# A change to a kernel

A Trainium2 kernel in raw Bass. Each change is traced through the code before it is run; then its result is given, and at the end why.

## The inputs

From the reference program:

~~~python
kernel_name = 'mk_xattn_ffn_d1_seqx_r2_4c7ecb'
~~~

The reference program's inputs, by name, type and shape:

~~~text
x: float32 [16, 512, 512]
ctx_1024: float32 [16, 77, 512]
L0_xattn_w_sim: float32 [1536]
L0_xattn_b_sim: float32 [1]
L0_xattn_W_qv: float32 [2048, 512]
L0_xattn_b_qv: float32 [512]
L0_ffn_W1: float32 [512, 2048]
L0_ffn_b1: float32 [2048]
L0_ffn_quantum_phases: float32 [2048]
L0_ffn_quantum_weights_real: float32 [2048]
L0_ffn_quantum_weights_imag: float32 [2048]
L0_ffn_W2: float32 [2048, 512]
L0_ffn_b2: float32 [512]
~~~

## The kernel

This version passes the check below. Parts that the changes do not touch are left out, as marked.

~~~python
from contextlib import ExitStack
import numpy as np
import concourse.bass as bass
from concourse import mybir
ALU = mybir.AluOpType
ACT = mybir.ActivationFunctionType
AX = mybir.AxisListType
F32 = mybir.dt.float32
F32R = mybir.dt.float32r
P = 128
TWO_PI = 2 * np.pi
TURN = 1 / TWO_PI
# ... lines 13 to 19 left out
def xattn_ffn(nc, x, ctx_rows, w_sim, b_sim, W_qv, b_qv, W1, b1, theta, w_real, w_imag, W2, b2, out):
    B, R, D = x.shape
    J = ctx_rows.shape[1]
    F = W1.shape[1]
    C = D // P
    RT = R // P
    FT = F // P
    CR = 112
    CN = B * J // CR
    JA = P - J
    JB = 2 * J - JA
    LATE = 4
# ... lines 32 to 34 left out
    NA = 10
# ... lines 36 to 38 left out
    assert R == 512 and D == 512 and CN * CR == B * J and (CN - LATE) % 2 == 1 and FT % 4 == 0 and B % 2 == 0
# ... lines 40 to 47 left out
    w2x_dram = nc.dram_tensor("w2x_dram", [FT, P, 2, D], F32).ap()
    wqx_dram = nc.dram_tensor("wqx_dram", [C, P, 2, D], F32).ap()
    g_dram = nc.dram_tensor("g_dram", [P, C, B * J], F32).ap()
    hqw_dram = nc.dram_tensor("hqw_dram", [B * J, D], F32).ap()
    v_dram = nc.dram_tensor("v_dram", [B * J, 1], F32).ap()
    with ExitStack() as ctx:
        def sb(name, shape, dt=F32):
            return ctx.enter_context(nc.sbuf_tensor(name, shape, dt))
        def psum(name, shape):
            return ctx.enter_context(nc.psum_tensor(name, shape, F32))
        def sem(name):
            return ctx.enter_context(nc.semaphore(name))
        acc = psum("acc", [P, RT, D])
        hid = psum("hid", [P, 2, R])
        mis = psum("mis", [P, 2, 512])
        w1_raw = sb("w1_raw", [P, 2, C, P])
        w1s = sb("w1s", [P, NW1, 2, C, P], F32R)
        w_raw = sb("w_raw", [P, 2, D])
        ws = sb("ws", [P, NW2, 2, D], F32R)
        w0_sb = sb("w0_sb", [P, C, D])
        w3_sb = sb("w3_sb", [P, C, D])
        T = sb("T", [P, 2, 2, C, R], F32R)
        X = sb("X", [P, 2, RT, D])
        xin1 = sb("xin1", [P, RT, D])
        xin = sb("xin", [P, 2, D])
        h2 = sb("h2", [P, 2, R])
        ph = sb("ph", [P, 2, R])
        kk = sb("kk", [P, R])
        act = sb("act", [P, 4, 2, R], F32R)
# ... lines 77 to 83 stand in the diff
        simt = tmp_w[0:J]
        g_raw = tmp_w[:, 0:C * J]
        prob = sb("prob", [P, RT, J])
        at_s = sb("at_s", [P, 2, R], F32R)
# ... lines 88 to 92 left out
        hqs = sb("hqs", [P, 2, D], F32R)
        hqw = sb("hqw", [P, 2, D], F32R)
# ... lines 95 to 126 left out
        s_const = sem("s_const"); s_w03 = sem("s_w03"); s_ident0 = sem("s_ident0")
        s_ident = sem("s_ident"); s_chain = sem("s_chain"); s_args = sem("s_args"); s_trig = sem("s_trig")
        s_mhalf = sem("s_mhalf"); s_cols = sem("s_cols"); s_w1q_raw = sem("s_w1q_raw")
        s_w1q_hi = sem("s_w1q_hi"); s_w1q_lo = sem("s_w1q_lo")
        c_raw = [sem(f"c_raw{i}") for i in range(2)]; c_vr = sem("c_vr"); c_v = sem("c_v")
        c_stored = [sem(f"c_stored{i}") for i in range(2)]
        p_stored = [sem(f"p_stored{i}") for i in range(2)]
        c_tr = sem("c_tr"); c_thi = sem("c_thi"); c_tlo = sem("c_tlo")
        c_ga = sem("c_ga"); c_gd = sem("c_gd"); c_mm = sem("c_mm"); c_out = sem("c_out")
        w_raw_in = [sem(f"w_raw_in{i}") for i in range(2)]; w1_raw_in = [sem(f"w1_raw_in{i}") for i in range(2)]
        w_in = [sem(f"w_in{i}") for i in range(NW2)]; w_st = [sem(f"w_st{i}") for i in range(NW2)]
        w1_in = [sem(f"w1_in{i}") for i in range(NW1)]; w1_st = [sem(f"w1_st{i}") for i in range(NW1)]
        w_hi = sem("w_hi"); w_lo = sem("w_lo")
        w1_hi = sem("w1_hi"); w1_lo = sem("w1_lo")
        hid_done = sem("hid_done"); t_done = sem("t_done"); h2_done = sem("h2_done"); k_done = sem("k_done")
        r_done = sem("r_done"); s_done = sem("s_done"); q_done = sem("q_done")
        act_hi = sem("act_hi"); act_lo = sem("act_lo"); ffn2_done = sem("ffn2_done")
        last_sum = sem("last_sum")
        a_evac = sem("a_evac"); b_evac = sem("b_evac"); out_stored = sem("out_stored")
        ctx_in = sem("ctx_in"); xin_in = sem("xin_in"); x_in = sem("x_in")
        ctx_hi = sem("ctx_hi"); g_lo = sem("g_lo"); hq_lo = sem("hq_lo")
        st1 = sem("st1"); mo1 = sem("mo1"); rs1 = sem("rs1"); xn1 = sem("xn1"); tr1 = sem("tr1")
        t1_hi = sem("t1_hi"); t1_lo = sem("t1_lo"); sim_done = sem("sim_done"); simt_done = sem("simt_done")
        simr_done = sem("simr_done"); rmax_done = sem("rmax_done"); shift_done = sem("shift_done")
        exp_done = sem("exp_done"); rsum_done = sem("rsum_done"); rrec_done = sem("rrec_done")
        prob_done = sem("prob_done"); mbc_done = sem("mbc_done"); gmax_done = sem("gmax_done")
        ebc_done = sem("ebc_done"); erec_done = sem("erec_done"); at_done = sem("at_done")
        split_hi = sem("split_hi"); split_lo = sem("split_lo"); at_out = sem("at_out")
        hqh_done = sem("hqh_done"); full_done = sem("full_done")
        hbr_done = sem("hbr_done"); hb_done = sem("hb_done")
# ... lines 157 to 163 stand in the diff
            if isinstance(count, int) and count <= 0:
                return
            eng.wait_ge(s, count)
        FIRST = NA - LAG
# ... lines 168 to 170 left out
        SPLITS.update({NA - 2: [FIRST], NA - 1: [FIRST + 1], NA: [FIRST + 2, FIRST + 3, FIRST + 4],
                       NA + 1: [FIRST + 5, FIRST + 6], NA + 2: [FIRST + 7, FIRST + 8], NA + 3: [FIRST + 9, FIRST + 10],
                       NA + 4: [FIRST + 11], NA + 5: [FIRST + 12]})
# ... lines 174 to 179 left out
        def place_w2(f, whole):
            return f if whole or f < FIRST else f + C
# ... lines 182 to 185 left out
        def eaten_at(p, last):
            if last or p < FIRST:
                return p + LAG
            if p < FIRST + C:
                return NA
            return max(p - C + LAG, NA + 2)
# ... lines 192 to 200 left out
        def wait_left(eng, b, p, last):
            q = p - 5
            if q < 0:
                if isinstance(b, int) and b == 0:
# ... lines 205 to 233 left out
        def single_step(step, s):
            step(s, s // 2, s % 2)
# ... lines 236 to 238 left out
        c_product = [X[0:CR, 1, q] for q in range(2)]
# ... lines 240 to 242 left out
        def _(sp):
# ... lines 244 to 246 left out
            def xin_load(n):
                sp.wait_ge(tr1, RT * n)
                sp.dma_start(xin1[:], x_rows[n]).then_inc(xin_in, 16)
            def x_load(n, par):
                need(sp, out_stored, 16 * (n - 1))
                sp.dma_start(X[:, par], x_rows[bass.ds(n, 1)].rearrange("b p t d -> (b p) t d")
                             ).then_inc(x_in, 16)
            def rows_in(s, q):
                need(sp, c_vr, s - 1)
                need(sp, c_tr, s - 1)
                sp.dma_start(c_rows[q], ctx_flat[bass.ds(s * CR, CR), :]).then_inc(c_raw[q], 16)
# ... lines 258 to 265 left out
            for dst, src in consts:
                sp.dma_start(dst, src).then_inc(s_const, 16)
            def product_out(s, q):
                sp.wait_ge(c_out, s + 1)
                sp.dma_start(hqw_dram[bass.ds(s * CR, CR), :], c_product[q]).then_inc(p_stored[q], 16)
            def rows_step(s, i, q):
# ... lines 272 to 276 left out
                sp.dma_start(v_dram[rows, :], vsum[0:CR, q:q + 1]).then_inc(c_stored[q], 16)
# ... lines 278 to 328 left out
            sp.wait_ge(p_stored[0], 16)
# ... lines 330 to 342 left out
            def attention_first():
# ... lines 344 to 346 left out
                for q in range(2):
                    sp.wait_ge(c_stored[q], 16 * 2 * ((CN + 1 - q) // 2))
                    sp.wait_ge(p_stored[q], 16 * ((CN + 1 - q) // 2))
            def body(b, par, first, last):
                n, pn = b + 1, 1 - par
# ... lines 352 to 375 left out
            def rest():
                for t in range(RT):
                    sp.wait_ge(b_evac, RT * (B - 1) + t + 1)
                    sp.dma_start(out_rows[B - 1, :, t], X[:, (B - 1) % 2, t]).then_inc(out_stored, 16)
# ... lines 380 to 382 left out
        def _(pe):
            def three(dst, w_hi, w_lo, m_hi, m_lo, start, stop, done=None):
# ... lines 385 to 387 left out
                if done is not None:
                    mm.then_inc(done, 1)
            def stacked(dst, w, m, start, stop, done=None):
                pe.matmul(dst, w(P, 0), m(P, 0), start=start, stop=False)
                mm = pe.matmul(dst, w(JB, 1), m(JB, 1), start=False, stop=stop)
                if done is not None:
                    mm.then_inc(done, 1)
            def turn_vectors():
                pe.wait_ge(s_const, 160)
                pe.transpose(hid[:, 0, 0:NV], tmp_w[0:NV, 0:P], ident[0:NV, 0:NV]).then_inc(s_cols, 1)
# ... lines 398 to 406 left out
            def turn_and_multiply(s, i, q):
# ... lines 408 to 412 left out
                if not (isinstance(s, int) and s < 2):
                    pe.wait_ge(c_out, s - 1)
                for c in range(C):
                    hq = c_turned[q][:, :, c * CR:(c + 1) * CR]
                    w = w1q[:, :, c]
                    three(hid[0:CR, q], hq[:, 0], hq[:, 1], w[:, 0], w[:, 1], c == 0, c == C - 1,
                          c_mm if c == C - 1 else None)
            def w1_ready(b, f):
                if isinstance(b, int) and b == 0:
# ... lines 422 to 424 left out
            def tile_ready(b, p):
                if isinstance(b, int) and b == 0:
# ... lines 427 to 429 left out
            def hidden(b, f, par):
                g = FT * b + f
                w1_ready(b, f)
                need(pe, h2_done, g - 1)
                if f == 0:
                    pe.wait_ge(t2_lo, RT * (b + 1))
                w = w1s[:, f % NW1]
                for c in range(C):
                    three(hid[:, f % 2], w[:, 0, c], w[:, 1, c], T[:, par, 0, c], T[:, par, 1, c],
                          c == 0, c == C - 1, hid_done if c == C - 1 else None)
            def second(b, f, whole, ready=False):
                g = FT * b + f
                pe.wait_ge(act_lo, g + 1)
                p = place_w2(f, whole)
# ... lines 444 to 446 left out
                begins = f == 0 or (f == NA - 3 and not whole)
                ends = f == FT - 1 or (f == NA - 4 and not whole)
                for t in range(RT):
                    if f == 0:
                        need(pe, b_evac, RT * (b - 1) + t + 1)
                    if f == NA - 3 and not whole:
                        pe.wait_ge(x2_done, RT * (b + 1) + t + 1)
                    a = act[:, f % 4, :, t * P:(t + 1) * P]
                    if f == FT - 1 and whole:
                        done = last_sum
                    else:
                        done = ffn2_done if t == RT - 1 else None
                    three(acc[:, t], a[:, 0], a[:, 1], w[:, 0], w[:, 1], begins, ends, done)
# ... lines 460 to 465 stand in the diff
            def tr_first(n, t):
                transpose_rows(n, t, xin1[:, t], xn1, tr1, (t2_lo, RT * n - 2 + t + 1) if t < 2 else (t1_lo, RT * n + t - 1))
            def tr_second(n, t):
                transpose_rows(n, t, xin[:, t % 2], xn2, tr2, (prt_done, C * n + 3 + t) if t < 2 else (t2_lo, RT * n + t - 1))
# ... lines 470 to 475 stand in the diff
                          c == 0, c == C - 1, sim_done if c == C - 1 else None)
            def sim_rows(n):
                pe.wait_ge(simt_done, n + 1)
                for t in range(RT):
                    tr = pe.transpose(mis[:, 1, t * J:(t + 1) * J], simt[:, t * P:(t + 1) * P], ident[0:J, 0:J])
                tr.then_inc(simr_done, 1)
            def spread_max(n):
                pe.wait_ge(rmax_done, n + 1)
                for t in range(RT):
                    tr = pe.transpose(mis[:, 0, t * P:(t + 1) * P], rmax[:, t:t + 1].to_broadcast([P, P]), ident[:])
                tr.then_inc(mbc_done, 1)
            def prob_turn(n):
                pe.wait_ge(split_lo, 2 * (n + 1))
                pe.wait_ge(ebc_done, n + 1)
                for t in range(RT):
                    rows = slice(t * P, (t + 1) * P)
                    pe.transpose(mis[:, 1, rows], split_prob[:, t, 0:P].bitcast(F32), ident[:])
                    tr = pe.transpose(mis[0:JB, 0, rows], split_prob[:, t, 2 * J:2 * J + JB].bitcast(F32), ident[:])
                tr.then_inc(at_done, 1)
            def hq_hat(n, c):
                if c == 0:
                    pe.wait_ge(at_out, 2 * (n + 1))
                    pe.wait_ge(hq_lo, 2 * (n + 1))
                if c >= 2:
                    pe.wait_ge(prt_done, C * n + c - 1)
                stacked(mis[:, c % 2], lambda k, a: hqs[0:k, a, c * P:(c + 1) * P], lambda k, a: at_s[0:k, a],
                        True, True, hqh_done)
            def products(n, par, first):
# ... lines 504 to 509 left out
                for c in range(C):
                    pe.wait_ge(w0_lo, C * n + c + 1)
                    for t in range(RT):
                        a = T[:, par, :, c, t * P:(t + 1) * P]
# ... lines 514 to 522 left out
            def product_tile(n, c, t):
                if t == 0:
                    pe.wait_ge(pr_lo, C * n + c + 1)
                    if isinstance(n, int) and n == 0:
# ... lines 527 to 530 left out
                w = ws[:, c if isinstance(n, int) and n == 0 else slot_of(FIRST + c)]
# ... lines 532 to 540 left out
            def attention_first():
                for s in range(CN - LATE, CN - 2):
                    single_step(turn_and_multiply, s)
                sim(0, 0)
                single_step(turn_and_multiply, CN - 2)
                sim_rows(0)
                spread_max(0)
                single_step(turn_and_multiply, CN - 1)
                prob_turn(0)
                hq_hat(0, 0)
                pe.wait_ge(c_gd, 2 * CN)
                pe.wait_ge(c_out, CN)
# ... lines 553 to 555 left out
            def body(b, par, first, last):
                n, pn = b + 1, 1 - par
                for f in range(FT):
                    if f == 3 and not last:
# ... lines 560 to 569 stand in the diff
                    if f == 1 and not last:
                        tr_first(n, 2)
                        tr_first(n, 3)
                    if f == 3 and not last:
                        sim_rows(n)
                    if f == NA - 1 and not last:
                        hq_hat(n, 0)
                    if f == NA and not last:
                        hidden(b, f + 1, par)
                        products(n, pn, False)
                        continue
                    if f == NA + 1 and not last:
                        continue
                    if f == NA + 2 and not last:
                        second(b, NA - LAG, False)
                        second(b, NA - LAG + 1, False)
# ... lines 586 to 591 left out
                    if f == NA + 3:
                        tr_second(n, 0)
                        tr_second(n, 1)
                    if f == NA + 4:
# ... lines 596 to 605 left out
        def _(sc):
            def turned_high(n, t, par, ready, done):
                sc.wait_ge(ready, RT * n + t + 1)
                nc.scalar.copy(T[:, par, 0, :, t * P:(t + 1) * P],
                               mis[:, t % 2].rearrange("p (c r) -> p c r", c=C)).then_inc(done, 1)
            for c in range(C):
# ... lines 612 to 623 stand in the diff
                nc.scalar.copy(c_turned[q][:, 0], acc[:, q, 0:C * CR]).then_inc(c_thi, 1)
                need(sc, c_stored[q], 32 * i)
                for c in range(2):
# ... lines 627 to 634 stand in the diff
                sc.wait_ge(ctx_in, 128 * (n + 1))
                need(sc, att_done, RT * n)
                nc.scalar.copy(gs[:, 0], g_raw).then_inc(ctx_hi, 1)
            def context_high(n):
                for raw, tail, dst in ((hq_raw, hq_tail, hqs), (hqw_raw, hqw_tail, hqw)):
                    nc.scalar.copy(dst[:, 0], raw).then_inc(ctx_hi, 1)
                    nc.scalar.copy(dst[TAIL:JB, 1], tail[TAIL:JB]).then_inc(ctx_hi, 1)
            def tile_high(p):
                s = slot_of(p)
                sc.wait_ge(w_raw_in[p % 2], 16 * (C // 2 + p // 2 + 1))
                wait_left(sc, 0, p, False)
                need(sc, w_st[s], 16 * (p // NW2))
                nc.scalar.copy(ws[:, s, 0], w_raw[:, p % 2]).then_inc(w_hi, 1)
            def w1_high(f):
                s = f % NW1
                sc.wait_ge(w1_raw_in[f % 2], 16 * (f // 2 + 1))
                need(sc, hid_done, f - NW1 + 1)
                need(sc, w1_st[s], 16 * (f // NW1))
                nc.scalar.copy(w1s[:, s, 0], w1_raw[:, f % 2]).then_inc(w1_hi, 1)
            def phase_and_hidden(b, f):
                g = FT * b + f
                sc.wait_ge(hid_done, g + 1)
                need(sc, q_done, g - 1)
                nc.scalar.activation(ph[:, f % 2], hid[:, f % 2], ACT.Identity, bias=hbias[:, f:f + 1],
                                     scale=HSCALE).then_inc(t_done, 1)
                need(sc, act_lo, g - 1)
                nc.scalar.activation(h2[:, f % 2], hid[:, f % 2], ACT.Identity, bias=b1c[:, f:f + 1],
                                     scale=1.0).then_inc(h2_done, 1)
            def relu_high(g, f):
                sc.wait_ge(q_done, g + 1)
                need(sc, ffn2_done, g - 3)
                nc.scalar.activation(act[:, f % 4, 0], h2[:, f % 2], ACT.Relu).then_inc(act_hi, 1)
            def sine(b, f):
                sc.wait_ge(r_done, FT * b + f + 1)
                nc.scalar.activation(ph[:, f % 2], ph[:, f % 2], ACT.Sin, scale=TWO_PI_BELOW).then_inc(s_done, 1)
            def sim_bias(n):
                sc.wait_ge(sim_done, n + 1)
                nc.scalar.activation(simt[:], mis[0:J, 0], ACT.Identity, bias=vj[0:J], scale=1.0
                                     ).then_inc(simt_done, 1)
            def exponentials(n):
                sc.wait_ge(shift_done, n + 1)
                nc.scalar.activation(prob[:], prob[:], ACT.Exp).then_inc(exp_done, 1)
                sc.wait_ge(gmax_done, n + 1)
                nc.scalar.activation(e_bc[:], mis[:, 0], ACT.Exp, bias=gmax[:], scale=1.0, accum_out=esum[:]
                                     ).then_inc(ebc_done, 1)
            def prob_high(n):
                sc.wait_ge(prob_done, n + 1)
                nc.scalar.copy(split_high[0], prob[:]).then_inc(split_hi, 1)
                nc.scalar.copy(split_high[1], prob[:]).then_inc(split_hi, 1)
            def stack_out(n):
                sc.wait_ge(at_done, n + 1)
                need(sc, att_done, RT * n)
                nc.scalar.copy(at_s[:, 0], mis[:, 1]).then_inc(at_out, 1)
            def w0_high(n, c):
                sc.wait_ge(w0t_done, C * n + c + 1)
                nc.scalar.copy(w0s[:, c % 2, 0], tmp_w[:]).then_inc(w0_hi, 1)
            def pr_high(n, c):
                sc.wait_ge(prt_done, C * n + c + 1)
                nc.scalar.copy(prs[:, c % 2, 0], full[:, c]).then_inc(pr_hi, 1)
            def attention_first():
                for s in range(CN - LATE, CN - 2):
# ... lines 696 to 701 stand in the diff
                sim_bias(0)
# ... lines 703 to 709 stand in the diff
                    pr_high(0, c)
                    if c == 1:
                        sc.wait_ge(s_args, 1)
# ... lines 713 to 715 left out
                for t in range(RT):
                    turned_high(0, t, 0, tr2, t2_hi)
            def body(b, par, first, last):
# ... lines 719 to 738 stand in the diff
                    if f == NA + 1 and first:
                        for p in splits(f, last):
                            tile_high(p)
# ... lines 742 to 745 left out
                        continue
                    if f == 1:
                        g_high(n)
# ... lines 749 to 761 stand in the diff
                        turned_high(n, 1, pn, tr2, t2_hi)
                    if f == NA + 4:
                        turned_high(n, 2, pn, tr2, t2_hi)
                        turned_high(n, 3, pn, tr2, t2_hi)
                    if f not in (NA, NA + 1) and first:
# ... lines 767 to 770 left out
            batches(sc, attention_first, body, rest)
        @block.vector
        def _(ve):
# ... lines 774 to 780 left out
            def stats_first(n, t):
                if n == 0:
                    ve.wait_ge(x_in, 16)
                    ve.bn_stats(st_x[:, t], X[:, 0, t]).then_inc(st1, 1)
                else:
                    ve.wait_ge(xin_in, 16 * n)
                    ve.wait_ge(xn1, RT * n)
                    ve.bn_stats(st_x[:, t], xin1[:, t]).then_inc(st1, 1)
            def norm_first(n, t):
                ve.wait_ge(rs1, n + 1)
                ve.tensor_scalar(xin1[:, t], X[:, 0, t] if n == 0 else xin1[:, t], mv_x[:, t, 1:2],
                                 rstd_x[:, t:t + 1], ALU.subtract, ALU.mult).then_inc(xn1, 1)
            def turned_low(n, t, par, high_done, done):
                ve.wait_ge(high_done, RT * n + t + 1)
                low(T[:, par, 1, :, t * P:(t + 1) * P], mis[:, t % 2].rearrange("p (c r) -> p c r", c=C),
                    T[:, par, 0, :, t * P:(t + 1) * P]).then_inc(done, 1)
            def phases():
                link(ve.tensor_scalar(kth[:], phase[:], float(TURN), ROUND, ALU.mult, ALU.add))
                link(ve.tensor_scalar(kth[:], kth[:], -ROUND, None, ALU.add))
                for part in (TP1, TP2, TP3):
                    link(ve.scalar_tensor_tensor(out=phase[:], in0=kth[:], scalar=-part, in1=phase[:],
                                                 op0=ALU.mult, op1=ALU.add))
# ... lines 803 to 805 left out
                link(ve.tensor_scalar(arg[:, 1], arg[:, 1], -1.0, float(np.pi / 2), ALU.mult, ALU.add))
                ve.tensor_scalar(kth[:], b1c[:], HSCALE, None, ALU.mult).then_inc(s_args, 1)
                ve.wait_ge(s_args, 1)
                link(ve.scalar_tensor_tensor(out=hbias[:], in0=phase[:], scalar=float(TURN), in1=kth[:],
                                             op0=ALU.mult, op1=ALU.add))
# ... lines 811 to 813 left out
                link(ve.tensor_tensor(camp[:], camp[:], kth[:], ALU.add))
# ... lines 815 to 817 left out
                stats_first(0, t)
            norm_first(0, 0)
            norm_first(0, 1)
            for c in range(C):
                ve.wait_ge(s_w1q_hi, c + 1)
                low(w1q[:, 1, c], w1q_raw[:, c], w1q[:, 0, c]).then_inc(s_w1q_lo, 1)
            turned_low(0, 0, 0, t1_hi, t1_lo)
            turned_low(0, 1, 0, t1_hi, t1_lo)
            ve.wait_ge(s_cols, 1)
# ... lines 827 to 832 stand in the diff
                ve.tensor_tensor_reduce(out=kk[0:CR], in0=c_rows[q], in1=e_bc[0:CR], scale=1.0, scalar=0.0,
                                        op0=ALU.mult, op1=ALU.add, accum_out=vraw[0:CR, q:q + 1]
                                        ).then_inc(c_vr, 1)
                ve.wait_ge(c_ga, 2 * (s + 1))
                low(c_turned[q][:, 1], acc[:, q, 0:C * CR], c_turned[q][:, 0]).then_inc(c_tlo, 1)
                need(ve, c_stored[q], 32 * i)
                ve.wait_ge(c_vr, s + 1)
                ve.tensor_tensor(vsum[0:CR, q:q + 1], vraw[0:CR, q:q + 1], bsim[0:CR], ALU.add).then_inc(c_v, 1)
# ... lines 841 to 846 stand in the diff
                ve.scalar_tensor_tensor(out=h2[:, f % 2], in0=ph[:, f % 2], scalar=camp[:, f:f + 1],
                                        in1=h2[:, f % 2], op0=ALU.mult, op1=ALU.add).then_inc(q_done, 1)
            def reduce_phase(b, f):
                g = FT * b + f
                ve.wait_ge(t_done, g + 1)
                need(ve, r_done, g)
                ve.tensor_scalar(kk[:], ph[:, f % 2], ROUND, -ROUND, ALU.add, ALU.add).then_inc(k_done, 1)
# ... lines 854 to 860 left out
            def g_low(n):
                ve.wait_ge(ctx_hi, 5 * n + 1)
                low(gs[:, 1], g_raw, gs[:, 0]).then_inc(g_lo, 1)
            def row_max(n):
                ve.wait_ge(simr_done, n + 1)
                s = mis[:, 1, 0:RT * J].rearrange("p (t j) -> p t j", t=RT)
                ve.tensor_reduce(rmax[:], s, AX.X, ALU.max).then_inc(rmax_done, 1)
                ve.wait_ge(rmax_done, n + 1)
                ve.tensor_tensor(prob[:], s, rmax[:].unsqueeze(2).to_broadcast([P, RT, J]), ALU.subtract
                                 ).then_inc(shift_done, 1)
            def probabilities(n):
                ve.wait_ge(mbc_done, n + 1)
                ve.tensor_reduce(gmax[:], mis[:, 0], AX.X, ALU.max, negate=True).then_inc(gmax_done, 1)
                ve.wait_ge(exp_done, n + 1)
                ve.tensor_reduce(rsum[:], prob[:], AX.X, ALU.add).then_inc(rsum_done, 1)
# ... lines 876 to 878 left out
                ve.tensor_tensor(prob[:], prob[:], rrec[:].unsqueeze(2).to_broadcast([P, RT, J]), ALU.mult
# ... lines 880 to 882 left out
            def prob_low(n):
                ve.wait_ge(split_hi, 2 * n + 2)
                low(split_prob[:, :, J:2 * J], prob[:], split_high[0]).then_inc(split_lo, 1)
                low(split_prob[:, :, 3 * J:2 * J + JB], prob[:, :, JA:J], split_high[0][:, :, JA:J]
                    ).then_inc(split_lo, 1)
            def second_stack_out(n):
                ve.wait_ge(at_done, n + 1)
# ... lines 890 to 896 stand in the diff
                                            ).then_inc(hbr_done, 1)
                if C - 1 not in chunks:
                    return
# ... lines 900 to 902 left out
            def w0_chunk(n, c):
                if c == 0:
                    ve.wait_ge(hb_done, n + 1)
                need(ve, w0_lo, C * n + c)
                ve.scalar_tensor_tensor(out=tmp_w[:], in0=w3_sb[:, c], scalar=hb[:, c:c + 1], in1=w0_sb[:, c],
                                        op0=ALU.mult, op1=ALU.add).then_inc(w0t_done, 1)
            def w0_low(n, c):
                ve.wait_ge(w0_hi, C * n + c + 1)
                low(w0s[:, c % 2, 1], tmp_w[:], w0s[:, c % 2, 0]).then_inc(w0_lo, 1)
            def pr_chunk(n, c):
                ve.wait_ge(hqh_done, C * n + c + 1)
                ve.tensor_tensor(full[:, c], mis[:, c % 2], full[:, c], ALU.mult).then_inc(prt_done, 1)
            def chunk_low(n, c):
                ve.wait_ge(pr_hi, C * n + c + 1)
                low(prs[:, c % 2, 1], full[:, c], prs[:, c % 2, 0]).then_inc(pr_lo, 1)
            def chunk(n, c):
                if c >= 2:
                    ve.wait_ge(chunk_done, (C - 1) * n + c - 1)
                w0_chunk(n, c)
                pr_chunk(n, c)
                w0_low(n, c)
                chunk_low(n, c)
# ... lines 925 to 931 stand in the diff
                    ve.wait_ge(x2_done, RT * n + t + 1)
                    ve.bn_stats(st[:, t], X[:, par, t]).then_inc(st2, 1)
            def norm_second(n, par, t):
                ve.wait_ge(rs2, t // 2 + 1 if isinstance(n, int) and n == 0 else n + 2)
                if t >= 2:
# ... lines 937 to 950 stand in the diff
                for t in range(RT):
                    if whole:
                        ve.wait_ge(last_sum, t + 1)
                    evacuate(par, t, b_evac)
            def attention_first():
                for s in range(CN - LATE, CN - 2):
                    single_step(low_parts, s)
                    if s - (CN - LATE) < 2:
                        turned_low(0, s - (CN - LATE) + 2, 0, t1_hi, t1_lo)
                g_low(0)
                single_step(low_parts, CN - 2)
                single_step(low_parts, CN - 1)
# ... lines 963 to 968 stand in the diff
                second_stack_out(0)
                row_mean(0, range(C // 2, C))
                ve.wait_ge(s_w03, 32)
                for c in range(C):
                    chunk(0, c)
# ... lines 974 to 977 left out
                attention_and_stats(0, 0)
                for t in range(RT):
                    norm_second(0, 0, t)
# ... lines 981 to 992 stand in the diff
                    if f == 2 and not last:
                        turned_low(n, 2, pn, t1_hi, t1_lo)
                        turned_low(n, 3, pn, t1_hi, t1_lo)
                        g_low(n)
                    if f == 4 and not last:
# ... lines 998 to 1007 stand in the diff
                    if f == NA + 4 and not last:
                        norm_second(n, pn, 2)
                        norm_second(n, pn, 3)
                    reduce_phase(b, f)
                    if f > 0 or not first:
                        sine_term(g - 1, (f - 1) % FT)
# ... lines 1014 to 1037 stand in the diff
                        turned_low(n, 1, pn, t2_hi, t2_lo)
                    if f == NA + 4:
                        turned_low(n, 2, pn, t2_hi, t2_lo)
                        turned_low(n, 3, pn, t2_hi, t2_lo)
# ... lines 1042 to 1048 left out
        def _(po):
# ... lines 1050 to 1055 left out
            po.memset(mscale[:, :, 2:3], 1.0 / D).then_inc(s_mhalf, 1)
# ... lines 1057 to 1086 left out
            def moments(s, m, d, v, r, t0, t1, stats_done, stats_count, step, count, done):
                po.wait_ge(stats_done, stats_count)
                halves = s[:, t0:t1].rearrange("p t (h k) -> p t h k", h=2)
                po.tensor_tensor(m[:, t0:t1], halves[:, :, 0], halves[:, :, 1], ALU.add).then_inc(step, 1)
                po.tensor_tensor(d[:, t0:t1], halves[:, :, 0, 1], halves[:, :, 1, 1], ALU.subtract).then_inc(step, 1)
                po.wait_ge(step, count - 3)
                po.tensor_tensor(m[:, t0:t1], m[:, t0:t1], mscale[:, t0:t1], ALU.mult).then_inc(step, 1)
                po.tensor_tensor(d[:, t0:t1], d[:, t0:t1], d[:, t0:t1], ALU.mult).then_inc(step, 1)
                po.wait_ge(step, count - 1)
                po.tensor_tensor(d[:, t0:t1], d[:, t0:t1], quarter[:, t0:t1], ALU.mult).then_inc(step, 1)
                po.wait_ge(step, count)
                po.tensor_tensor(v[:, t0:t1], m[:, t0:t1, 2], d[:, t0:t1], ALU.add).then_inc(step, 1)
                po.wait_ge(step, count + 1)
                po.tensor_tensor(v[:, t0:t1], v[:, t0:t1], eps_t[:, t0:t1], ALU.add).then_inc(step, 1)
                po.wait_ge(step, count + 2)
                po.tensor_tensor(r[:, t0:t1], v[:, t0:t1], mhalf[:, t0:t1], ALU.pow).then_inc(done, 1)
            def deviation_first(n):
                moments(st_x, mv_x, dev_x, vareps_x, rstd_x, 0, RT, st1, RT * (n + 1), mo1, 7 * n + 5, rs1)
            def deviation_second(n):
# ... lines 1106 to 1119 stand in the diff
                po.wait_ge(w_hi, c + 1)
                po.tensor_tensor(ws[:, c, 1], w_raw[:, c % 2], ws[:, c, 0].bitcast(F32), ALU.subtract
                                 ).then_inc(w_lo, 1)
            def tile_low(p):
                po.wait_ge(w_hi, count_of(0, p) + 1)
                slot = ws[:, slot_of(p)]
                po.tensor_tensor(slot[:, 1], w_raw[:, p % 2], slot[:, 0].bitcast(F32), ALU.subtract
                                 ).then_inc(w_lo, 1)
            def context_low(n):
# ... lines 1129 to 1166 stand in the diff
                        for p in splits(f, last):
                            tile_low(p)
                    weights(b, f, first, last)
                    if last:
                        continue
                    if f == 2:
# ... lines 1173 to 1186 stand in the diff
                    for s in range(NW1):
                        po.wait_ge(w1_st[s], 16 * (FT // NW1))
            batches(po, attention_first, body, lambda: None)
_INS = ['x', 'ctx_1024', 'L0_xattn_w_sim', 'L0_xattn_b_sim', 'L0_xattn_W_qv', 'L0_xattn_b_qv', 'L0_ffn_W1', 'L0_ffn_b1',
# ... lines 1191 to 1207 left out
~~~

## The check

Each version is built for the chip and then run in the instruction-level simulator with its race detector on. The run must end, and the outputs must be finite and agree with the reference within bounds. A version can fail by a data race, a semaphore race, a deadlock, NaN or inf, wrong values, a read of memory that it has not written, or a refusal by the build. The simulator fills memory that was never written with NaN and refuses most reads of bytes that still belong to an earlier tile.

## Change 1, to the kernel above

~~~diff
--- before.py
+++ after.py
@@ -77,7 +77,8 @@
         prs = sb("prs", [P, 2, 2, R], F32R)
         w0s = sb("w0s", [P, 2, 2, D], F32R)
         full = sb("full", [P, C, R])
-        hq_raw, hqw_raw, hq_tail, hqw_tail = (full[:, c] for c in range(4))
+        ctx_raw = sb("ctx_raw", [P, 4, D])
+        hq_raw, hqw_raw, hq_tail, hqw_tail = (ctx_raw[:, c] for c in range(4))
         tmp_w = sb("tmp_w", [P, D])
         bqv_bc = sb("bqv_bc", [P, D])
         b2_bc = sb("b2_bc", [P, D])
@@ -157,7 +158,7 @@
         w0t_done = sem("w0t_done"); w0_hi = sem("w0_hi"); w0_lo = sem("w0_lo")
         prt_done = sem("prt_done"); pr_hi = sem("pr_hi"); pr_lo = sem("pr_lo")
         chunk_done = sem("chunk_done"); att_done = sem("att_done")
-        xb_done = sem("xb_done"); x2_done = sem("x2_done"); xb2_done = sem("xb2_done")
+        x2_done = sem("x2_done"); xb2_done = sem("xb2_done")
         st2 = sem("st2"); mo2 = sem("mo2"); rs2 = sem("rs2"); xn2 = sem("xn2"); tr2 = sem("tr2")
         t2_hi = sem("t2_hi"); t2_lo = sem("t2_lo")
         def need(eng, s, count):
@@ -460,6 +461,8 @@
             def transpose_rows(n, t, rows, ready, done, left):
                 pe.wait_ge(ready, RT * n + t + 1)
                 need(pe, *left)
+                if done is tr1 and t >= 2:
+                    pe.wait_ge(full_done, RT * n + t - 1)
                 for c in range(C):
                     tr = pe.transpose(mis[:, t % 2, c * P:(c + 1) * P], rows[:, c * P:(c + 1) * P], ident[:])
                 tr.then_inc(done, 1)
@@ -470,6 +473,7 @@
             def sim(n, par):
                 pe.wait_ge(g_lo, n + 1)
                 pe.wait_ge(t1_lo, RT * (n + 1))
+                pe.wait_ge(full_done, RT * (n + 1))
                 for c in range(C):
                     g = gs[:, :, c * J:(c + 1) * J]
                     three(mis[0:J, 0], g[:, 0], g[:, 1], T[:, par, 0, c], T[:, par, 1, c],
@@ -560,10 +564,10 @@
                         sim(n, pn)
                     if f == 5 and not last:
                         spread_max(n)
+                    if f != NA + 1 or last:
+                        hidden(b, f, par)
                     if f == 8 and not last:
                         prob_turn(n)
-                    if f != NA + 1 or last:
-                        hidden(b, f, par)
                     if f == 0 and not last:
                         tr_first(n, 0)
                         tr_first(n, 1)
@@ -612,12 +616,11 @@
                 if c == 0:
                     sc.wait_ge(s_w1q_raw, 16)
                 nc.scalar.copy(w1q[:, 0, c], w1q_raw[:, c]).then_inc(s_w1q_hi, 1)
-            turned_high(0, 0, 0, tr1, t1_hi)
-            turned_high(0, 1, 0, tr1, t1_hi)
-            def product_copy(s, i, q):
-                sc.wait_ge(c_mm, s + 1)
-                need(sc, p_stored[q], 16 * i)
-                nc.scalar.copy(c_product[q], hid[0:CR, q]).then_inc(c_out, 1)
+            def full_copy(n, t):
+                if t == 0:
+                    need(sc, pr_lo, C * n)
+                nc.scalar.copy(full[:, :, t * P:(t + 1) * P], mis[:, t % 2].rearrange("p (c r) -> p c r", c=C)
+                               ).then_inc(full_done, 1)
             def high_parts(s, i, q):
                 sc.wait_ge(c_tr, s + 1)
                 need(sc, c_mm, s - 1)
@@ -627,8 +630,9 @@
                     nc.scalar.activation(c_gfull[q][:, c * CR:(c + 1) * CR], acc[:, q, c * CR:(c + 1) * CR],
                                          ACT.Identity, bias=w1c[:, c:c + 1], scale=w3c[:, c:c + 1]
                                          ).then_inc(c_ga, 1)
-                if not (isinstance(s, int) and s == 0):
-                    product_copy(s - 1, i + q - 1, 1 - q)
+            for t in range(2):
+                turned_high(0, t, 0, tr1, t1_hi)
+                full_copy(0, t)
             sc.wait_ge(s_chain, 1)
             context_steps(sc, high_parts)
             def g_high(n):
@@ -696,6 +700,7 @@
                     single_step(high_parts, s)
                     if s - (CN - LATE) < 2:
                         turned_high(0, s - (CN - LATE) + 2, 0, tr1, t1_hi)
+                        full_copy(0, s - (CN - LATE) + 2)
                 g_high(0)
                 single_step(high_parts, CN - 2)
                 context_high(0)
@@ -703,7 +708,6 @@
                 single_step(high_parts, CN - 1)
                 exponentials(0)
                 prob_high(0)
-                single_step(product_copy, CN - 1)
                 stack_out(0)
                 for c in range(C):
                     w0_high(0, c)
@@ -719,20 +723,22 @@
                 n, pn = b + 1, 1 - par
                 for f in range(FT):
                     g = FT * b + f
-                    if f == 1 and not last:
-                        turned_high(n, 0, pn, tr1, t1_hi)
-                        turned_high(n, 1, pn, tr1, t1_hi)
-                    if f == 2 and not last:
-                        turned_high(n, 2, pn, tr1, t1_hi)
-                        turned_high(n, 3, pn, tr1, t1_hi)
+                    if f in (1, 2) and not last:
+                        for t in (2 * f - 2, 2 * f - 1):
+                            turned_high(n, t, pn, tr1, t1_hi)
+                        for t in (2 * f - 2, 2 * f - 1):
+                            full_copy(n, t)
                     if f == 3 and not last:
                         sim_bias(n)
                     if f == 5 and not last:
                         exponentials(n)
                     if f == 6 and not last:
                         prob_high(n)
-                    if f == 8 and not last:
+                    if f == NA - 1 and not last:
+                        w0_high(n, 0)
                         stack_out(n)
+                    if f == NA and not last:
+                        w0_high(n, 1)
                     phase_and_hidden(b, f)
                     if first and f < FT - 2:
                         w1_high(f + 2)
@@ -749,13 +755,13 @@
                     if f == 2:
                         context_high(n)
                     if f == NA - 1:
-                        w0_high(n, 0)
                         pr_high(n, 0)
                     if f == NA:
                         for c in range(1, C):
                             if first:
                                 tile_high(SPLITS[NA][c - 1])
-                            w0_high(n, c)
+                            if c >= 2:
+                                w0_high(n, c)
                             pr_high(n, c)
                     if f == NA + 3:
                         turned_high(n, 0, pn, tr2, t2_hi)
@@ -827,6 +833,10 @@
             link(ve.tensor_copy(cols[:], hid[:, 0, 0:NV]))
             norm_first(0, 2)
             norm_first(0, 3)
+            def product_add(s, i, q):
+                ve.wait_ge(c_mm, s + 1)
+                need(ve, p_stored[q], 16 * i)
+                ve.tensor_tensor(c_product[q], hid[0:CR, q], bqv_bc[0:CR], ALU.add).then_inc(c_out, 1)
             def low_parts(s, i, q):
                 ve.wait_ge(c_raw[q], 16 * i + 16)
                 need(ve, c_vr, s)
@@ -841,6 +851,9 @@
                 for c in range(2, C):
                     ve.tensor_scalar(c_gfull[q][:, c * CR:(c + 1) * CR], acc[:, q, c * CR:(c + 1) * CR],
                                      w3c[:, c:c + 1], w1c[:, c:c + 1], ALU.mult, ALU.add).then_inc(c_gd, 1)
+                if not (isinstance(s, int) and s == 0):
+                    product_add(s - 1, i + q - 1, 1 - q)
+            ve.wait_ge(s_const, 160)
             context_steps(ve, low_parts)
             def sine_term(g, f):
                 ve.wait_ge(s_done, g + 1)
@@ -890,7 +903,7 @@
                 ve.tensor_copy(at_s[0:JB, 1], mis[0:JB, 0]).then_inc(at_out, 1)
             def row_mean(n, chunks=range(C)):
                 for c in chunks:
-                    ve.wait_ge(full_done, C * n + c + 1)
+                    ve.wait_ge(full_done, RT * (n + 1))
                     need(ve, w0_lo if c == 0 else hbr_done, C * n + c)
                     ve.tensor_tensor_reduce(out=tmp_w[:], in0=full[:, c], in1=e_bc[:], scale=1.0, scalar=0.0,
                                             op0=ALU.mult, op1=ALU.add, accum_out=hb_raw[:, c:c + 1]
@@ -925,7 +938,7 @@
             def evacuate(par, t, done):
                 ve.tensor_tensor(X[:, par, t], X[:, par, t], acc[:, t], ALU.add).then_inc(done, 1)
             def attention_and_stats(n, par):
-                ve.wait_ge(xb_done, n + 1)
+                ve.wait_ge(x_in, 16 * (n + 1))
                 for t in range(RT):
                     ve.wait_ge(att_done, RT * n + t + 1)
                     evacuate(par, t, x2_done)
@@ -937,14 +950,17 @@
                     ve.wait_ge(tr2, RT * n + t - 1)
                 ve.tensor_scalar(xin[:, t % 2], X[:, par, t], mv[:, t, 1:2], rstd[:, t:t + 1],
                                  ALU.subtract, ALU.mult).then_inc(xn2, 1)
+            def add_b2(n, par, t):
+                ve.wait_ge(x2_done, RT * n + t + 1)
+                ve.tensor_tensor(X[:, par, t], X[:, par, t], b2_bc[:], ALU.add).then_inc(xb2_done, 1)
             def add_first_part(b, par):
-                ve.wait_ge(xb2_done, 2 * (b + 1))
+                ve.wait_ge(xb2_done, RT * (b + 1))
                 ve.wait_ge(ffn2_done, FT * b + NA - LAG)
                 for t in range(RT):
                     evacuate(par, t, a_evac)
             def add_last_part(b, par, whole):
                 if whole:
-                    ve.wait_ge(xb2_done, 2 * (b + 1))
+                    ve.wait_ge(xb2_done, RT * (b + 1))
                 else:
                     ve.wait_ge(ffn2_done, FT * (b + 1))
                     ve.wait_ge(a_evac, RT * (b + 1))
@@ -963,6 +979,7 @@
                 row_max(0)
                 probabilities(0)
                 prob_low(0)
+                single_step(product_add, CN - 1)
                 for t in range(RT):
                     stats_first(1, t)
                 row_mean(0, range(0, C // 2))
@@ -981,12 +998,18 @@
                     if t >= 1:
                         turned_low(0, t - 1, 0, t2_hi, t2_lo)
                 turned_low(0, RT - 1, 0, t2_hi, t2_lo)
+                add_b2(0, 0, 0)
+                add_b2(0, 0, 1)
             def body(b, par, first, last):
                 n, pn = b + 1, 1 - par
                 for f in range(FT):
                     g = FT * b + f
+                    if f == NA - 1 and not last:
+                        w0_low(n, 0)
+                        second_stack_out(n)
                     if f == NA and not last:
-                        add_first_part(b, par)
+                        w0_low(n, 1)
+                        chunk_low(n, 0)
                     if f == 1 and not last:
                         turned_low(n, 0, pn, t1_hi, t1_lo)
                         turned_low(n, 1, pn, t1_hi, t1_lo)
@@ -998,10 +1021,6 @@
                         row_max(n)
                     if f == 5 and not last:
                         probabilities(n)
-                    if f == 7 and not last:
-                        prob_low(n)
-                    if f == 8 and not last:
-                        second_stack_out(n)
                     if f == NA + 3 and not last:
                         norm_second(n, pn, 0)
                         norm_second(n, pn, 1)
@@ -1014,24 +1033,37 @@
                         relu_low(g - 1, (f - 1) % FT)
                     if f == 2 and not first:
                         add_last_part(b - 1, pn, False)
+                    if f == 0:
+                        add_b2(b, par, 2)
+                        add_b2(b, par, 3)
                     if last:
                         continue
+                    if f == FT - 1:
+                        add_b2(n, pn, 0)
+                        add_b2(n, pn, 1)
                     if f == NA + 1:
                         attention_and_stats(n, pn)
                     if f == 3 and n + 1 < B:
                         for t in range(RT):
                             stats_first(n + 1, t)
                     if f == 6:
+                        prob_low(n)
                         row_mean(n, range(0, C // 2))
                     if f == 7:
                         row_mean(n, range(C // 2, C))
                     if f == 8 and n + 1 < B:
                         for t in range(RT):
                             norm_first(n + 1, t)
+                    if f == NA - 2:
+                        w0_chunk(n, 0)
                     if f == NA - 1:
-                        chunk(n, 0)
+                        add_first_part(b, par)
+                        pr_chunk(n, 0)
+                        w0_chunk(n, 1)
                     if f == NA:
-                        for c in range(1, C):
+                        pr_chunk(n, 1)
+                        chunk_low(n, 1)
+                        for c in range(2, C):
                             chunk(n, c)
                     if f == NA + 3:
                         turned_low(n, 0, pn, t2_hi, t2_lo)
@@ -1106,14 +1138,6 @@
                 moments(st, mv, dev, vareps, rstd, 0, RT, st2, RT * (n + 1), mo2, 7 * (n + 1) + 5, rs2)
             def deviation_second_half(half):
                 moments(st, mv, dev, vareps, rstd, 2 * half, 2 * half + 2, st2, 2 * half + 2, mo2, 7 * half + 5, rs2)
-            def whole(n, c, par):
-                if c == 0:
-                    need(po, pr_lo, C * n)
-                    po.wait_ge(t1_lo, RT * (n + 1))
-                    po.wait_ge(g_lo, n + 1)
-                    po.wait_ge(hq_lo, 2 * (n + 1))
-                po.tensor_tensor(full[:, c], T[:, par, 0, c].bitcast(F32), T[:, par, 1, c].bitcast(F32), ALU.add
-                                 ).then_inc(full_done, 1)
             def first_tile(c):
                 po.wait_ge(w_raw_in[c % 2], 16 * (c // 2 + 1))
                 po.tensor_tensor(ws[:, c, 0], w_raw[:, c % 2], ones[:].to_broadcast([P, D]), ALU.mult).then_inc(w_hi, 1)
@@ -1129,38 +1153,20 @@
                 po.wait_ge(ctx_hi, 5 * (n + 1))
                 for raw, dst in ((hq_raw, hqs), (hqw_raw, hqw)):
                     po.tensor_tensor(dst[0:J, 1], raw[0:J], dst[0:J, 0].bitcast(F32), ALU.subtract).then_inc(hq_lo, 1)
-            def add_bqv(n, par):
-                po.wait_ge(x_in, 16 * (n + 1))
-                if isinstance(n, int) and n == 0:
-                    po.wait_ge(s_const, 160)
-                    po.wait_ge(xn1, RT)
-                po.tensor_tensor(X[:, par], X[:, par], bqv_bc[:].unsqueeze(1).to_broadcast([P, RT, D]), ALU.add
-                                 ).then_inc(xb_done, 1)
-            def add_b2(n, par, t0, t1):
-                if t0 == 0:
-                    po.wait_ge(xn2, RT * (n + 1))
-                po.tensor_tensor(X[:, par, t0:t1], X[:, par, t0:t1],
-                                 b2_bc[:].unsqueeze(1).to_broadcast([P, t1 - t0, D]), ALU.add).then_inc(xb2_done, 1)
             deviation_first(0)
             for c in range(C):
                 first_tile(c)
-            add_bqv(0, 0)
             def attention_first():
                 context_low(0)
-                for c in range(C):
-                    whole(0, c, 0)
                 w1_low(0)
                 w1_low(1)
                 deviation_first(1)
                 deviation_second_half(0)
                 deviation_second_half(1)
-                add_b2(0, 0, 0, 2)
             def body(b, par, first, last):
                 n, pn = b + 1, 1 - par
                 for f in range(FT):
                     g = FT * b + f
-                    if f == 0:
-                        add_b2(b, par, 2, RT)
                     if first and f < FT - 2:
                         w1_low(f + 2)
                     if first:
@@ -1173,14 +1179,8 @@
                         context_low(n)
                     if f == 4 and n + 1 < B:
                         deviation_first(n + 1)
-                    if 3 <= f < 3 + C:
-                        whole(n, f - 3, pn)
-                    if f == NA:
-                        add_bqv(n, pn)
                     if f == NA + 1:
                         deviation_second(n)
-                    if f == NA + 4:
-                        add_b2(n, pn, 0, 2)
                 if first:
                     for s in range(NW2):
                         po.wait_ge(w_st[s], 16 * (STREAM // NW2))
~~~

### Trace

1. Hunks in order.
- `ctx_raw` [P,4,D] replaces `full` behind `hq_raw`, `hqw_raw` and both tails: 4·512·4 = 8 KiB per partition.
- `xb_done` is dropped.
- PE `transpose_rows` (tr1, t≥2) and `sim` gain `full_done` waits on `mis`; `prob_turn` moves after `hidden`.
- ACT: `product_copy` goes; `full_copy` reads `mis[:, t % 2]`, writes `full` and increments `full_done`. `w0_high` and `stack_out` move to f = 9 and 10.
- DVE: `product_add` (`hid` + `bqv_bc` into `X[0:CR,1,q]`, `c_out`); `row_mean` waits `full_done` RT(n+1); `attention_and_stats` waits `x_in`; `add_b2` is per t; chunk steps are spread over f = 8..10.
- Pool: `whole`, `add_bqv` and `add_b2` are removed.

2. Space. NW1, NW2 and several buffers are left out, so the total cannot be formed; the increase is 8 KiB.

3. `ctx_raw` reuse. Its readers are ACT `context_high` and Pool `context_low`. The SP load's wait is left out. A wait that freed `full` (`pr_lo`) would also cover them, since `hq_hat` waits `hq_lo` 2(n+1), and `hqh_done`, `pr_chunk` and `pr_lo` follow.

4. bqv moved. Is it arithmetically the same? `prob` is multiplied by `rrec`, so its rows sum to one, and adding bqv to every `hqw` row adds bqv to each output row. The product lines using `hqw` are left out. `tensor_tensor` has one PSUM input (`hid`) and an SBUF output, which is legal. DVE waits `s_const` 160 first.

5. `product_add` counts. At s=1 (i=0,q=1) the call is (0,0,0): `c_mm` ≥ 1. At s=2 (i=1,q=0) it is (1,0,1): `c_mm` ≥ 2. At s=CN-1 it is CN-2: `c_mm` ≥ CN-1. The last is `single_step(product_add, CN - 1)` after `prob_low(0)`. PE at s waits `c_out` s-1, meaning product s-2, issued in `low_parts(s-1)`. PE's multiply CN-2 precedes `sim_rows`, so `low_parts(CN-1)` can finish before `row_max`. Multiply CN-1 comes after `spread_max` and before `prob_turn(0)`; DVE has then done `row_max`, and `prob_low` needs only ACT. No cycle shows; how the turn part is placed within the step is left out.

6. X ordering without Pool. `add_bqv` waited `xn1` RT before writing X[:,0]. DVE's `turned_low(0,3)` waits `t1_hi` 4, behind tr1 4 and `xn1` 4, so the reads of X are complete before `evacuate`. Removed `xn2` wait: `turned_low(0,3)` waits `t2_hi` 4, behind tr2 and `xn2` 4, before `add_b2(0,0,0)`. In the body, tiles 0 and 1 are turned at f=13 and get b2 at FT-1; tiles 2 and 3 are turned at f=14 and get it at f=0 of the next batch. `xb2_done` reaches 4 per batch, matching `RT * (b + 1)`. X for n=1 comes through `x_in` 32, the count Pool used.

7. `full` lifetime. `full_copy(n,0)` waits `pr_lo` C·n, so all chunks of earlier batches have been read; for n=0 `need` skips it. Layout: `full[:, :, t*P:(t+1)*P]` receives `mis` as (c r), the same as T, so four copies cover all of `full`. `row_mean` waits 4(n+1), and RT = C = 4 keeps any hidden total count the same.

8. Middle trip, f = 8..10. DVE f=8 `w0_chunk(n,0)`; ACT f=9 `w0_high(n,0)`, then `stack_out`; DVE f=9 `w0_low(n,0)`, `second_stack_out`. `prob_turn` at PE f=8 needs `prob_low`, issued by DVE at f=6 after ACT's `prob_high`. PE f=9 `hq_hat(n,0)` gets `at_out` 2(n+1). `add_first_part` at DVE f=9 needs `ffn2_done` FIRST; with the end at f = NA-4 = 6, FIRST = 7, LAG = 3, and tile 6 falls at PE f=9. Then `pr_chunk(n,0)`, ACT `pr_high(n,0)`, and DVE f=10 `chunk_low(n,0)`. `w0_chunk(n,1)` needs `w0_lo` C·n+1, already issued. `tmp_w` is therefore handed over in order, and nothing circular appears.

9. PE writes to `mis`. `tr_first(n,2)` overwrites bank 0 after `t1_lo` RT·n+1 and `full_done` RT·n+1; tile 3 needs +2 of each. `sim` needs all four. Both readers are therefore finished before either rewrite.

10. Are the two readers ordered with each other? DVE's `turned_low(n,t)` waits only `ve.wait_ge(high_done, RT * n + t + 1)`, that is `t1_hi`, then reads `mis[:, t % 2]`. ACT runs `turned_high(0, t, 0, tr1, t1_hi)` and then `full_copy(0, t)`, whose only wait is `pr_lo`, absent at n=0. Nothing makes `full_copy(0,0)` wait for `t1_lo` 1, or `turned_low(0,0)` for `full_done` 1. Once `t1_hi` is 1, ACT and DVE may both stream bank 0 over all 128 partitions.

11. Does read against read matter? The Trainium skill's PSUM page says any two of the three engines on one bank and quadrant collide, ScalarE read with VectorE read included: it raises an error and readers mostly get wrong data. The printed code fits that rule: `low_parts` waits `c_ga` 2(s+1), after ACT's last read of `acc[:, q]`, although `low` consumes only the high copy. `exponentials` waits `gmax_done` after DVE's read of `mis[:, 0]`. In both places one reader is held for the other.

12. Does the body close it? At f=1 ACT issues high 0, high 1, copy 0, copy 1. DVE's low 0 is released by `t1_hi` RT·n+1 and may be delayed until copy 0; low 1 and copy 1 share bank 1. The stagger changes timing, but no semaphore joins `full_copy` and `turned_low`. The same pair repeats at f=2 and in `attention_first` for t = 2, 3.

13. Weighing. Counts, buffer reuse and bias placement close on the printed lines. The unordered pair `full_copy` / `turned_low` on one `mis` bank exists from the first tile, on every schedule without an order between them. The forecast is a PSUM bank conflict reported there; the remaining doubt is whether the detector counts two reads.

Verdict before the run: it fails with a data race (chance of passing: 37 in 100).

### Result

The version failed with a data race.

~~~text
PsumBankConflict: PSUM bank conflict (core 0): DVE READ(mis) and the earlier Activation READ(mis) both use PSUM bank 6, partitions 0-31, and nothing orders them: the earlier instruction is Activation instruction #6 and engine DVE is only synchronized with Activation instructions through #5.
Prior Instruction I-11632 : ACT TensorCopy out=[dt.float32@full_set:[[2048, 128], [512, 4], [1, 128]]] in=[dt.float32@mis_set:[[1024, 128], [1, 512]]]  update:S[full_done]++1
Current Instruction I-15302 : DVE TensorTensor wait:S[t1_hi]>=1 out=[dt.float32r@T_set+2048:[[8192, 128], [512, 4], [1, 128]]] in=[dt.float32@mis_set:[[1024, 128], [1, 512]], dt.float32@T_set:[[8192, 128], [512, 4], [1, 128]]] op=AluOpType.subtract  update:S[t1_lo]++1
~~~

## Trying a fix

Step 10 found it. Activation instruction #6 is `full_copy(0, 0)`; the DVE TensorTensor is `turned_low(0, 0)`, whose `t1_hi` >= 1 covers Activation only through #5, `turned_high(0, 0)`. Both read `mis` bank 6. Waiting on `full_done` in the shared `turned_low` orders every first-norm pair.

~~~diff
--- before.py
+++ after.py
@@ -799,4 +799,6 @@
             def turned_low(n, t, par, high_done, done):
                 ve.wait_ge(high_done, RT * n + t + 1)
+                if done is t1_lo:
+                    ve.wait_ge(full_done, RT * n + t + 1)
                 low(T[:, par, 1, :, t * P:(t + 1) * P], mis[:, t % 2].rearrange("p (c r) -> p c r", c=C),
                     T[:, par, 0, :, t * P:(t + 1) * P]).then_inc(done, 1)
~~~

Copy t of batch n brings `full_done` to RT·n+t+1, so each low read now follows its copy; the `t2` calls are untouched. The new risk is a cycle: `full_copy` waits for DVE only through `pr_lo` of earlier batches, issued before these low reads, so none appears. No space is added. A later fault that the first one hid, above all in the left-out load waits for `ctx_raw`, remains possible. Chance of passing: 83 in 100.

The patched version passed the check.

The run confirms that the added `full_done` wait closes the conflict and that nothing later fails the check; the patched version was not run on a chip. It cures the fault for all four tiles of every batch, and the f = 1 and f = 2 places were not tested alone. It gives up the overlap of `turned_low` with `full_copy` on one tile and, at f = 1 and f = 2, also that of the first low read with the second `turned_high`, which ACT issues before the first copy; the rest of the change stays. The sentence on the cycle left out a path: copies 2 and 3 also follow DVE through `tr1`, which waits for `xn1` and for `t1_lo` of the tile two before. DVE issues those before the low read that waits, so there is still no cycle.

## Why change 1 failed

The deciding rule is that ScalarE and VectorE reads of one PSUM bank and quadrant must be ordered with each other. It comes from the message and the Trainium skill's PSUM page. Before the change Pool's `whole` made `full` from `T`, so `t1_hi` came after ACT's only read of the tile in `mis`. That page measured an error and mostly wrong data for overlapping reads, so a chip run in which these two overlap would be harmed (not run).

The trace in hindsight. The forecast before the run was right, and step 10 decided it. Step 12's extension to the body follows from the printed lines, but the message shows only the first tile, and the patched version mends all places at once. In step 11 the `c_ga` wait is the stronger example: `gmax_done` is needed anyway, because `gmax` is the bias of that activation. Steps 3 and 4 lean on left-out load and product lines, and step 8's LAG = 3 is inferred from the `begins` and `ends` constants. Step 1 is wrong on one move: `w0_high` for chunks 0 and 1 already stood in trips 9 and 10 and only comes earlier within them, and `stack_out` alone changes trip, from 8 to 9. The result settles step 13's doubt: the detector does count two reads.

To carry over. When a change lets a second engine access a PSUM bank and quadrant that another engine already reads, check that semaphores, directly or through a chain, order the two accesses with each other, reads included, and not merely both before the next TensorE write.
